# A change to a kernel

A Trainium2 kernel in Tile for eight cores. Each change is traced through the code before it is run; then its result is given, and at the end why.

## The inputs

From the reference program:

~~~python
kernel_name = 'mk_vit_tower_cls_d1_tok_img1024_r4_862aa5'
~~~

The reference program's inputs, by name, type and shape, before any split over the cores:

~~~text
x: bfloat16 [64, 3, 224, 224]
cls_tok: bfloat16 [1, 1, 256]
L0_tok_W_embed: bfloat16 [768, 256]
L0_tok_b_embed: bfloat16 [256]
L0_tok_pos_embed: bfloat16 [1, 196, 256]
L0_attn_W_qkv: bfloat16 [768, 256]
L0_attn_b_qkv: bfloat16 [768]
L0_attn_W_proj: bfloat16 [256, 256]
L0_attn_b_proj: bfloat16 [256]
L0_attn_proj_mat: bfloat16 [64, 16]
L0_ffn_gate_w: bfloat16 [256, 32]
L0_ffn_gate_b: bfloat16 [32]
L0_ffn_w1: bfloat16 [32, 256, 1024]
L0_ffn_b1: bfloat16 [32, 1024]
L0_ffn_w2: bfloat16 [32, 1024, 256]
L0_ffn_b2: bfloat16 [32, 256]
~~~

## The kernel

This version passes the check below. Parts that the changes do not touch are left out, as marked.

~~~python
from contextlib import ExitStack
import numpy as np
import ml_dtypes
import concourse.bass as bass
import concourse.tile as tile
from concourse import mybir
from concourse.replica_groups import get_cc_xor_peer_info
BF = mybir.dt.bfloat16
F32 = mybir.dt.float32
F16 = mybir.dt.float16
U32 = mybir.dt.uint32
ALU = mybir.AluOpType
ACT = mybir.ActivationFunctionType
AX = mybir.AxisListType
NT = 13
TOK = 1576
RPC = 128 * NT
EARLY = 6
CAP = 946
BIG = 100000.0
IMG = 197
ALL8 = ("core_a", "core_b", "hbm")
def input_shard_spec():
    return {
        "x": (ALL8, None, None, None),
        "L0_ffn_w1": (ALL8, None, None),
        "L0_ffn_b1": (ALL8, None),
        "L0_ffn_w2": (ALL8, None, None),
        "L0_ffn_b2": (ALL8, None),
    }
def _pairs():
    res = []
    for i in range(NT):
        n = min(128, TOK - i * 128)
        for b in range(8):
            lo = max(0, b * IMG - i * 128)
            hi = min(n, (b + 1) * IMG - i * 128)
            if hi > lo:
                res.append((i, b, lo, hi))
    return res
def _pack(nc, pool, name, parts, dt, eng):
    arr = np.ascontiguousarray(np.concatenate([p.reshape(128, -1) for p in parts.values()], axis=1))
    d = nc.inline_tensor(arr, name=name + "_c")
    t = pool.tile(list(arr.shape), dt, name=name)
# ... lines 45 to 55 left out
    def __init__(self, banks):
        self.free = {}
        self.busy = {}
        self.banks = {k: [(0.0, b) for b in v] for k, v in banks.items()}
        self.jobs = []
        self.end = 0.0
        self.seq = 0
    def spawn(self, gen, prio, ready=None):
        job = [self.end + 0.2 if ready is None else ready, prio, self.seq, gen, None]
        self.seq += 1
        job[4] = next(gen)
        self.jobs.append(job)
    def alloc(self, kind):
        lst = self.banks[kind]
        k = min(range(len(lst)), key=lambda z: lst[z][0])
        return lst.pop(k)[1]
    def release(self, kind, bank):
        self.banks[kind].append((self.end + 0.15, bank))
    def run(self):
        while self.jobs:
            best = None
            for job in self.jobs:
                eng, cost, kind, cond = job[4]
                if cond is not None and not cond():
                    continue
                start = max(self.free.get(eng, 0.0), job[0])
                if kind is not None:
                    if not self.banks[kind]:
                        continue
                    start = max(start, min(t for t, _ in self.banks[kind]))
                key = (round(start / 0.15), job[1], job[2])
                if best is None or key < best[0]:
                    best = (key, start, job)
            _, start, job = best
            eng, cost = job[4][0], job[4][1]
            self.end = start + cost
            self.free[eng] = self.end
            self.busy[eng] = self.busy.get(eng, 0.0) + cost
            end = self.end
            try:
                job[4] = next(job[3])
                job[0] = end + (0.13 if job[4][0] == eng else 0.2)
            except StopIteration:
                self.jobs.remove(job)
def kernel(tc, ins, outs):
# ... lines 101 to 105 left out
    xg = nc.dram_tensor("xg", [8, RPC, 256], BF)
    rret = nc.dram_tensor("rret", [32 * 1024, 256], BF)
    addd = nc.dram_tensor("addd", [2, IMG, 256], BF)
# ... lines 109 to 128 left out
    def row(v):
        return np.tile(np.asarray(v, np.float32), (128, 1))
    with (
        tc.sbuf_pool(name="const", bufs=1) as cp,
        tc.sbuf_pool(name="big", bufs=1) as bigp,
    ):
        es = ExitStack()
# ... lines 136 to 139 left out
        banks = [psb.tile([128, 512], F32, name=f"bank{j}") for j in range(8)]
        for t in banks:
            nc.vector.memset(t[:], 0.0)
        order = _Order({"m": banks[0:7]})
        kvb = banks[7][:, 0:272].rearrange("p (a b) -> p a b", b=34)
        xs = bigp.tile([97, TOK, 16], BF, name="xs", offset=0)
        we = ep.tile([97, 8, 256], BF, name="we")
        addt = ep.tile([128, NT, 256], BF, name="addt")
        xsi = xs[:, :, :].rearrange("p (b t) x -> p b (t x)", b=8)
        wev = ins["L0_tok_W_embed"].rearrange("(q s m) e -> s q m e", s=2, m=8)
        def load_image(b, parts=(0, 1), engs=None):
            for s in parts:
                for c in range(3):
                    p0 = s * 48 + c * 16
                    src = ins["x"][b, c].rearrange("(h y) w -> y h w", y=16)[:, :, 8 * s : 224]
                    dst = xsi[p0 : p0 + 16, b, 16:].rearrange("p (h w) -> p h w", w=224)[:, :, 0 : 224 - 8 * s]
                    (engs or nc.sync).dma_start(out=dst, in_=src)
        af = addd[:, :, :].rearrange("b t e -> (b t) e")
        def load_add(i):
            n = min(128, TOK - i * 128)
            o = (i * 128) % IMG
            nc.sync.dma_start(out=addt[:n, i, :], in_=af[o : o + n])
# ... lines 162 to 170 left out
        wqn = ep.tile([128, 6, 256], BF, name="wqn")
# ... lines 172 to 176 left out
        pmn = cp.tile([64, 16], BF, name="pmn")
        nc.gpsimd.dma_start(out=pmn[:], in_=ins["L0_attn_proj_mat"][:, :])
        bn = cp.tile([38, 128], BF, name="bn")
        nc.gpsimd.dma_start(out=bn[0:32], in_=ins["L0_ffn_b1"].rearrange("e (f p) -> (e f) p", p=128))
        nc.gpsimd.dma_start(out=bn[32:38], in_=ins["L0_attn_b_qkv"].rearrange("(o p) -> o p", p=128))
        cf = _pack(nc, cp, "cff", {
            "pm4": pm4m, "half": np.stack([np.arange(128) < 64, np.arange(128) >= 64], axis=1).astype(np.float32),
            "vmask": vm, "iota32": row(np.arange(32)), "tokid": tokid_n, "srcoff": row(np.arange(8) * RPC),
            "thr": row(np.tile(np.arange(3) * 128.0 + 640.5, 4)),
            "below": row([1.0 if c < me else 0.0 for me in range(8) for c in range(8)])}, F32, nc.gpsimd)
        bvb = cp.tile([128, 256], BF, name="bvb")
# ... lines 188 to 190 left out
        bpb = cp.tile([128, 256], BF, name="bpb")
        nc.gpsimd.dma_start(out=bpb[:], in_=ins["L0_attn_b_proj"].rearrange("(o e) -> o e", o=1).broadcast_to([128, 256]))
        wpn = ep.tile([128, 2, 256], BF, name="wpn")
        nc.gpsimd.dma_start(out=wpn[:], in_=ins["L0_attn_W_proj"].rearrange("(o p) d -> p o d", p=128))
        gbb = cp.tile([128, 32], BF, name="gbb")
        nc.gpsimd.dma_start(out=gbb[:], in_=ins["L0_ffn_gate_b"].rearrange("(o e) -> o e", o=1).broadcast_to([128, 32]))
        gw = cp.tile([128, 2, 32], BF, name="gw")
# ... lines 198 to 209 left out
        mask = cp.tile([128, 8], F32, name="mask")
        nc.vector.tensor_copy(mask[:], below[:, bass.ds(pid_v * 8, 8)])
        onesm = cp.tile([128, 128], BF, name="onesm")
        nc.vector.memset(onesm[:], 1.0)
        eps4 = cp.tile([128, 1], F32, name="eps4")
        nc.vector.memset(eps4[:], 1e-4)
        eps6 = cp.tile([128, 1], F32, name="eps6")
        nc.vector.memset(eps6[:], 1e-6)
        mhalf = cp.tile([128, 1], F32, name="mhalf")
        nc.vector.memset(mhalf[:], -0.5)
        one1 = cp.tile([128, 1], F32, name="one1")
        nc.vector.memset(one1[:], 1.0)
        warm = cp.tile([128, 1], F32, name="warm")
        nc.scalar.activation(warm[:], eps4[:], ACT.Exp)
        wqT = ep.tile([128, 2, 768], BF, name="wqT")
        wpT = cp.tile([128, 2, 256], BF, name="wpT")
        bT = cp.tile([128, 38], F32, name="bT")
        p4 = cp.tile([128, 2, 256], BF, name="p4")
        pmr = ep.tile([64, 8, 16], BF, name="pmr")
        esel2 = ep.tile([128, 2, 4, 256], BF, name="esel2")
# ... lines 230 to 271 left out
        h2 = cp.tile([128, NT, 256], F32, name="h2")
        h = h2
        qpT = ep.tile([128, 8, RPC], BF, name="qpT")
        attnT = ep.tile([128, 2, RPC], BF, name="attnT")
        xn2 = cp.tile([128, NT, 256], BF, name="xn2")
        mpk = [ep.tile([128, 128], BF, name=f"mpk{i}") for i in range(6)]
        for t in mpk:
            nc.gpsimd.memset(t[:], 0.0)
        kvs = [ep.tile([128, 8, 34], BF, name=f"kvs{i}") for i in range(2)]
        for t in kvs:
            nc.gpsimd.memset(t[:], 0.0)
        vaug = ep.tile([128, len(pairs), 16, 17], BF, name="vaug")
        nc.gpsimd.tensor_copy(vaug[:, :, :, 16], vmask.rearrange("p (k o) -> p k o", o=1).broadcast_to([128, len(pairs), 16]))
        nc.gpsimd.memset(xn2[:, 12, :], 0.0)
        oh = cp.tile([128, 2, NT, 32], BF, name="oh")
        ohs = cp.tile([128, NT, 32], BF, name="ohs")
        mxv = cp.tile([128, NT, 8], F32, name="mxv")
        mxi = cp.tile([128, NT, 8], U32, name="mxi")
        ei = cp.tile([128, NT, 2], F32, name="ei")
# ... lines 291 to 294 left out
        w1s = bigp.tile([128, 4, 2, 1024], BF, name="w1s", offset=0)
        w2s = bigp.tile([128, 4, 8, 256], BF, name="w2s", offset=16384)
        b2b = bigp.tile([128, 4, 256], BF, name="b2b", offset=32768)
        flags = {}
        state = {"done": 0, "ns": 0, "hold": 0}
        def bf_bank(bank):
            return bank[:, :].bitcast(BF)
        def token_gen(i):
# ... lines 303 to 313 left out
            st = wp.tile([128, 6], F32, name="bsta", bufs=6)
            mv = wp.tile([128, 2], F32, name="bmva", bufs=6)
            rs = wp.tile([128, 2], F32, name="brsa", bufs=6)
# ... lines 317 to 325 left out
            xn = wp.tile([128, 256], BF, name="xn", bufs=6)
# ... lines 327 to 334 left out
            xT = wp.tile([128, 2, 128], BF, name="xT", bufs=6)
# ... lines 336 to 345 left out
            qkT = wp.tile([128, 4, 128], BF, name="qkT", bufs=6)
# ... lines 347 to 350 left out
            mx = wp.tile([128, 2, 2, 8], F32, name="mx", bufs=6)
            mp = mpk[i % 6]
            F = {}
            cnt_ = {"red": 0}
            def reduce_gen(kq, r):
                f = F[kq, r]
                yield ("DVE", 0.6, None, None)
                nc.vector.tensor_reduce(mx[:n, r, kq, :], f[:n].rearrange("p (h f) -> p h f", f=64), AX.X, ALU.max)
                cnt_["red"] += 1
                if kq == 0:
                    order.release("m", f)
# ... lines 362 to 382 left out
            mT = wp.tile([128, 128], BF, name="mT", bufs=6)
# ... lines 384 to 386 left out
            kp = wp.tile([128, 8, 128], BF, name="kp", bufs=6)
            parts = {"n": 0}
            def kexp_gen(r, f):
                yield ("ACT", 0.57, None, None)
                nc.scalar.activation(kp[:n, r * 4 : r * 4 + 4, :].rearrange("p a b -> p (a b)"), f[:n], ACT.Exp, bias=eps4[:n])
                order.release("m", f)
                parts["n"] += 1
                if parts["n"] == 2:
                    state["hold"] -= 1
            def qexp_gen(r, f):
                yield ("ACT", 0.57, None, None)
                nc.scalar.activation(qpT[:, r * 4 : r * 4 + 4, t0 : t0 + n],
                                     f[:].rearrange("p (a t) -> p a t", t=128)[:, :, :n], ACT.Exp, bias=eps4[:])
                order.release("m", f)
                flags["q", i] = flags.get(("q", i), 0) + 1
# ... lines 402 to 441 left out
        def bias_gen(i, n):
            yield ("POOL", 0.62, None, None)
            nc.gpsimd.tensor_tensor(h[:n, i, :], h[:n, i, :], bpb[:n], ALU.add)
            flags["h", i] = True
# ... lines 446 to 459 left out
        def image_gen(b, sub, i):
# ... lines 461 to 472 left out
            den = wp.tile([128, 16], F32, name="den", bufs=4)
# ... lines 474 to 477 left out
            a_ = wp.tile([128, 16, 16], BF, name="attn", bufs=3)
# ... lines 479 to 494 left out
        def proj_gen(i):
# ... lines 496 to 504 left out
            st = wp.tile([128, 6], F32, name="bstb", bufs=4)
            mv = wp.tile([128, 2], F32, name="bmvb", bufs=4)
            rs = wp.tile([128, 1], F32, name="brsb", bufs=4)
# ... lines 508 to 514 left out
            xf = wp.tile([128, 256], F32, name="xf", bufs=3)
# ... lines 516 to 521 left out
            xl = wp.tile([128, 256], BF, name="xl", bufs=3)
# ... lines 523 to 532 left out
            if i in sends:
                a, b = sends[i]
                incs.append(cc.remote_dma_broadcast_einops(xgv[:, :, a:b, :], xn2[:, a:b, :], remote_sem=sem[state["ns"]],
                                                           repeat="R p t f -> S R p t f", exact_deps=True))
                state["ns"] += 1
# ... lines 538 to 543 left out
            xt = wp.tile([128, 4, 128], BF, name="xt2", bufs=3)
# ... lines 545 to 551 left out
            lg = wp.tile([128, 32], F32, name="lg", bufs=3)
# ... lines 553 to 569 left out
        acc = cp.tile([128, NT + 1, 32], BF, name="acc")
        nc.gpsimd.memset(acc[:, 0, :], 0.0)
        neg = cp.tile([128, 128], BF, name="neg")
        nc.gpsimd.memset(neg[:], -1.0)
        state["acc"] = 0
        cntall = cp.tile([128, 8, 64], F32, name="cntall")
        maprx = cp.tile([128, 2, 8, 32], F32, name="maprx")
        with tc.collective(replica_groups=[list(range(8))], shared_outs=[xg[:], cntall[:], maprx[:]], sems=7) as cc:
            sem = cc.sems
            xgv = xg[:].rearrange("r (p t) f -> r p t f", p=128)
            sends = {3: (0, 4), 7: (4, 8), 9: (8, 10), 11: (10, 12)}
            incs = []
            with tc.manual_schedule(engines={mybir.EngineType.PE, mybir.EngineType.Activation, mybir.EngineType.DVE, mybir.EngineType.Pool}):
                for i in range(NT):
                    order.spawn(token_gen(i), i, 2.2 * i)
# ... lines 585 to 597 left out
            with tc.manual_schedule(engines={mybir.EngineType.PE, mybir.EngineType.Activation, mybir.EngineType.DVE, mybir.EngineType.Pool}):
# ... lines 599 to 601 left out
                cnt = rp.tile([128, 64], F32, name="cnt")
                nc.vector.tensor_copy(cnt[:], cps[:, 0:64])
                inc = cc.remote_dma_broadcast_einops(cntall[:], cnt[:], remote_sem=sem[5], repeat="R p e -> S p R e")
                cc.wait_inc(sem[5], inc, acquire=[cntall[:]])
                incs.append(cc.remote_dma_broadcast_einops(xgv[:, :, 12:13, :], xn2[:, 12:13, :], remote_sem=sem[4],
                                                           repeat="R p t f -> S R p t f", exact_deps=True))
                for z, inc in enumerate(incs):
                    cc.wait_inc(sem[z], inc, acquire=[xg[:]])
                cnt1 = rp.tile([128, 32], F32, name="cnt1")
                nc.vector.tensor_scalar(cnt1[:], cnt[:, 0:32], -1.0, None, ALU.add)
                ei4 = rp.tile([128, 2, NT], F32, name="ei4")
                nc.vector.tensor_scalar(ei4[:], ei[:].rearrange("p i k -> p k i"), 4.0, None, ALU.mult)
                wk = rp.tile([128, NT, 2], F32, name="wk")
                dl = rp.tile([128, NT], F32, name="dl")
                nc.vector.tensor_tensor(dl[:], mxv[:, :, 1], mxv[:, :, 0], ALU.subtract)
                ex = rp.tile([128, NT], F32, name="ex")
# ... lines 618 to 620 left out
                tmp = rp.tile([128, 2, NT, 32], F32, name="tmp")
                pkl = rp.tile([128, 2, NT], F32, name="pkl")
                pk = rp.tile([128, 2, NT], F32, name="pk")
                nc.vector.tensor_tensor(tmp[:], pps[:, 0 : NT * 32].rearrange("p (o i e) -> p o i e", o=1, e=32).broadcast_to([128, 2, NT, 32]), oh[:], ALU.mult)
                nc.vector.tensor_reduce(pkl[:], tmp[:], AX.X, ALU.add)
                pks = rp.tile([128, 2, NT], F32, name="pks")
                nc.vector.tensor_copy(pks[:, :, 0:EARLY], pkl[:, :, 0:EARLY])
                nc.vector.tensor_scalar(pks[:, :, EARLY:NT], pkl[:, :, EARLY:NT], -1.0, None, ALU.mult)
                t1 = rp.tile([128, 4, 64], F32, name="t1")
                t2 = rp.tile([128, 2, 64], F32, name="t2")
                t3 = rp.tile([128, 2, 32], F32, name="t3")
                tot = rp.tile([128, 32], F32, name="tot")
                top = rp.tile([128, 32], F32, name="top")
# ... lines 634 to 640 left out
                base = rp.tile([128, 2, 32], F32, name="base")
                tb = rp.tile([128, 32], F32, name="tb")
                ww = rp.tile([128, 2, 32], F32, name="ww")
# ... lines 644 to 653 left out
                slot = rp.tile([128, 2, NT], F32, name="slot")
                pos = rp.tile([128, 2, NT], F32, name="pos")
                drop = rp.tile([128, 2, NT], F32, name="drop")
                hi_ = rp.tile([128, 2, NT], F32, name="hi_")
                lo_ = rp.tile([128, 2, NT], F32, name="lo_")
                eh = rp.tile([128, 2, NT], F32, name="eh")
# ... lines 660 to 670 left out
                nlo = rp.tile([128, 2, NT], F32, name="nlo")
# ... lines 672 to 674 left out
                for z in range(2 * NT):
                    k, i = z // NT, z % NT
                    A = mp.tile([128, 128], F16, name="A", bufs=26)
                    (nc.gpsimd if z % 3 == 1 else nc.vector).tensor_scalar(A[:], iotaa, eh[:, k, i : i + 1], tokid[:, i : i + 1], ALU.is_equal, ALU.mult)
                    B = mp.tile([128, 256], F16, name="B", bufs=26)
                    if z % 13 in (2, 5, 8, 11):
                        D = mp.tile([128, 256], F16, name="D", bufs=10)
# ... lines 682 to 689 left out
                mapl = rp.tile([128, 32, 4, 2], F32, name="mapl")
                nc.vector.tensor_copy(mapl[:, :, :, 0], mps[:, 0:128].rearrange("p (e j) -> p e j", j=4))
                nc.scalar.copy(mapl[:, :, :, 1], mps2[:, 0:128].rearrange("p (e j) -> p e j", j=4))
                inc = cc.remote_dma_broadcast_einops(maprx[:, 0], mapl[:].rearrange("p (s e) j h -> p s (e j h)", s=8), remote_sem=sem[6],
                                                     rearrange="R p S f -> S p R f")
                cc.wait_inc(sem[6], inc, acquire=[maprx[:, 0]])
        es4.close()
        mw = es3.enter_context(tc.sbuf_pool(name="moew", bufs=2))
        fin = rp.tile([128, 7, NT, 256], BF, name="fin")
        with tc.collective(replica_groups=[list(range(8))], shared_outs=[rret[:], fin[:]], sems=15) as cc:
            sem = cc.sems
            nc.vector.scalar_tensor_tensor(maprx[:, 1], maprx[:, 0], 0.5, srcoff.rearrange("p (c o) -> p c o", o=1).broadcast_to([128, 8, 32]),
                                           ALU.is_gt, ALU.mult)
            gs = rp.tile([128, 32], F32, name="gs")
            nc.vector.tensor_reduce(gs[:], maprx[:].rearrange("p z c f -> p f (z c)"), AX.X, ALU.add)
            gidx = rp.tile([128, 32], U32, name="gidx")
# ... lines 706 to 709 left out
            kept = rp.tile([128, 4], F32, name="kept")
            wid = rp.tile([128, 4, 5], U32, name="wid")
            wf = rp.tile([128, 4, 5], F32, name="wf")
            nc.vector.tensor_copy(kept[:], tot[:, bass.ds(pid_v * 4, 4)])
            nc.vector.tensor_scalar(wf[:, :, 0], kept[:], -320.0, 16.0, ALU.add, ALU.max)
            nc.vector.tensor_scalar(wf[:, :, 0], wf[:, :, 0], 320.0, None, ALU.min)
            nc.vector.tensor_scalar(wf[:, :, 1], kept[:], -640.0, 16.0, ALU.add, ALU.max)
            nc.vector.tensor_tensor(wf[:, :, 2:5], kept[:].rearrange("p (e o) -> p e o", o=1).broadcast_to([128, 4, 3]),
                                    thr.rearrange("p (e a) -> p e a", a=3), ALU.is_gt)
            nc.vector.tensor_scalar(wf[:, :, 2:5], wf[:, :, 2:5], 240.0, 16.0, ALU.mult, ALU.add)
            nc.vector.tensor_copy(wid[:], wf[:])
            jf = rp.tile([128, 2, NT], F32, name="jf")
            rk = rp.tile([128, 2, NT], F32, name="rk")
            late = rp.tile([128, 2, NT], F32, name="late")
            ridx = rp.tile([128, 2, NT], U32, name="ridx")
            ridl = rp.tile([128, 2, NT], U32, name="ridl")
            nlate = rp.tile([128, 1], F32, name="nlate")
            nlb = rp.tile([128, 1], BF, name="nlb")
            redo = rp.tile([128, 1], U32, name="redo")
            xgf = xg[:].rearrange("r t f -> (r t) f")
            order = _Order({"m": banks2})
            tiles = ((0, 5), (5, 8))
            def groups(p, e):
                if p == 0:
                    return [(0, 128, None), (128, 384, None), (384, 640, None)] if e == 0 else [(0, 320, None), (320, 640, 5 * e)]
                return [(0, 306, 5 * e + 1)]
            ready = {}
            def gather_gen(m):
                p, e, a = jobs[m]
                xe = mw.tile([128, 256], BF, name="xe", bufs=18)
                yield ("POOL", 0.97, None, lambda: m < 18 or ready.get(("x",) + jobs[m - 18]))
                nc.gpsimd.indirect_dma_start(
                    out=xe[:], out_offset=None, in_=xgf,
                    in_offset=bass.IndirectOffsetOnAxis(ap=gidx[:, e * 8 + a : e * 8 + a + 1], axis=0))
                if a == tiles[p][0]:
                    n = 640 - 256 * p
                    state2[p, e] = (mw.tile([128, 2, n], BF, name=f"xeT{p}", bufs=2), mw.tile([128, 8, n], BF, name=f"hT{p}", bufs=2))
                order.spawn(xt_gen(p, e, a, xe, state2[p, e][0]), 4 * p + e, order.end + 2.3)
                if a == tiles[p][0]:
                    for g in range(len(groups(p, e))):
                        order.spawn(w1_gen(p, e, g, *state2[p, e]), 4 * p + e + 0.1 * (g + 1))
                if m < 31:
                    order.spawn(gather_gen(m + 1), 4 * p + e, order.end)
            def xt_gen(p, e, a, xe, xeT):
                yield ("PE", 0.12, "m", lambda: e < 2 or ready.get(("w1", p, e - 2)))
                bk = order.alloc("m")
                tp = bf_bank(bk)
                for k in range(2):
                    nc.tensor.transpose(tp[:, k * 128 : k * 128 + 128], xe[:, k * 128 : k * 128 + 128], ident)
                yield ("DVE", 0.2, None, None)
                a0 = (a - tiles[p][0]) * 128
                nc.vector.tensor_copy(xeT[:, :, a0 : a0 + 128], tp[:, 0:256].rearrange("p (k t) -> p k t", k=2))
                order.release("m", bk)
                ready["x", p, e, a] = True
            def w1_gen(p, e, g, xeT, hT):
                c0, c1, reg = groups(p, e)[g]
                b0 = tiles[p][0]
                need = range(b0 + c0 // 128, b0 + (c1 + 127) // 128)
                dyn = (lambda ap: ap) if reg is None else (lambda ap: ap.shape_from_register(nc.tensor.shape_register(reg)))
                for f in range(8):
                    yield ("PE", 0.0009 * (c1 - c0), "m", lambda: all(ready.get(("x", p, e, a)) for a in need) and (e < 2 or ready.get(("w2", p, e - 2))) and (reg is None or ready.get(("r", e))))
                    hp = order.alloc("m")
                    for k in range(2):
                        nc.tensor.matmul(dyn(hp[:, 0 : c1 - c0]), lhsT=w1s[:, e, k, f * 128 : f * 128 + 128],
                                         rhs=dyn(xeT[:, k, c0:c1]), start=(k == 0), stop=(k == 1))
                    order.spawn(gelu_gen(p, e, g, f, hp, hT), 4 * p + e)
                if c1 == 640 or p:
                    ready["w1", p, e] = True
            def gelu_gen(p, e, g, f, hp, hT):
                c0, c1 = (0, 384) if p else groups(p, e)[g][0:2]
                yield ("ACT", 0.15 + 0.00083 * (c1 - c0), None, None)
                nc.scalar.activation(hT[:, f, c0:c1], hp[:, 0 : c1 - c0], ACT.Gelu, bias=bT[:, e * 8 + f : e * 8 + f + 1])
                order.release("m", hp)
                ready["h", p, e, g] = ready.get(("h", p, e, g), 0) + 1
                if ready["h", p, e, g] == 8:
                    ready["c", p, e] = 384 if p else c1
                if ready["h", p, e, g] == 8 and g == 0:
                    order.spawn(w2_gen(p, e, hT), 4 * p + e)
            def w2_gen(p, e, hT):
                ye = mw.tile([128, 5 - 2 * p, 256], BF, name=f"ye{p}", bufs=2)
                for a in range(*tiles[p]):
                    yield ("PE", 0.86, "m", lambda: ready.get(("c", p, e), 0) >= (a + 1 - tiles[p][0]) * 128)
                    yp = order.alloc("m")
                    dyn = (lambda ap: ap.shape_from_register(nc.tensor.shape_register(5 * e + a - 3))) if p else (lambda ap: ap)
                    a0 = (a - tiles[p][0]) * 128
                    for f in range(8):
                        nc.tensor.matmul(dyn(yp[:, 0:256]), lhsT=hT[:, f, a0 : a0 + 128],
                                         rhs=dyn(w2s[:, e, f, :]), start=(f == 0), stop=(f == 7))
                    order.spawn(out_gen(p, e, a, yp, ye), 4 * p + e)
                ready["w2", p, e] = True
            def width_gen(e):
                yield ("PE", 2.0, None, None)
                _, vals = nc.values_load_multi_w_load_instructions(wid[0:1, e, :], engines=(mybir.EngineType.PE,), min_val=16, max_val=512,
                    skip_runtime_bounds_check_because="the widths are clamped to 16..320 where they are computed")
                for j0, j1 in ((0, 4), (4, 5)):
                    nc.tensor.move_shape([nc.tensor.shape_register(5 * e + j) for j in range(j0, j1)],
                                         [[(1, vals[j]), (1, 1), (1, 1), (1, 1)] for j in range(j0, j1)])
                ready["r", e] = True
            rinc = {}
            def out_gen(p, e, a, yp, ye):
                yield ("DVE", 0.34, None, None)
                nc.vector.tensor_tensor(ye[:, a - tiles[p][0], :], yp[:, 0:256], b2b[:, e, :], ALU.add)
                order.release("m", yp)
                ready["s", p, e] = ready.get(("s", p, e), 0) + 1
                if a in (1, 4, 6, 7):
                    order.spawn(back_gen(p, e, {1: 0, 4: 2, 6: 5, 7: 7}[a], a + 1, ye), -1)
            def back_gen(p, e, a0, a1, ye):
                yield ("POOL", 0.3, None, None)
                n = 640 - 256 * p
                r0 = p * 32 * 640 + 8 * e * n
                b0 = tiles[p][0]
                m = CAP - 896 if a0 == 7 else 128
                dst = rret[r0 : r0 + 8 * n].rearrange("(j a p) f -> j p a f", j=8, p=128)[:, :m, a0 - b0 : a1 - b0, :]
                rinc[p, e] = rinc.get((p, e), 0) + cc.remote_dma_broadcast_einops(
                    dst, ye[:m, a0 - b0 : a1 - b0, :], remote_sem=sem[4 * p + e], repeat="R p a f -> S R p a f", exact_deps=True)
                if p == 0 and e == 3 and a1 == 5:
                    for z in range(4):
                        cc.wait_inc(sem[z], rinc[0, z], acquire=[rret[z * 8 * 640 : (z + 1) * 8 * 640, :]])
                if p == 1 and e == 1 and a1 == 8:
                    order.spawn(early_gen(0, 7), 20)
                if p == 1 and e == 3 and a1 == 8:
                    order.spawn(early_gen(7, 2 * EARLY), 20)
                    order.spawn(add_gen(), 21, order.end + 9.0)
            def early_gen(lo, hi):
                for m in range(lo, hi):
                    i, k = m // 2, m % 2
                    yield ("POOL", 0.97, None, lambda: ready.get("zero") == 2 and ready.get("ridx"))
                    nc.gpsimd.indirect_dma_start(
                        out=ys[:, k, i, :], out_offset=None, in_=rret[0 : 32 * 640, :],
                        in_offset=bass.IndirectOffsetOnAxis(ap=ridx[:, k, i : i + 1], axis=0), bounds_check=32 * 640 - 1, oob_is_err=False)
            def add_gen():
                for i in range(EARLY):
                    yield ("DVE", 0.9, None, lambda: ready.get(("s", 1, 3)) == 3)
                    add(i)
            def add(i):
                n = min(128, TOK - i * 128)
                for k in range(2):
                    nc.vector.scalar_tensor_tensor(h2[:n, i, :] if k == 0 else ys[:n, 1, i, :], ys[:n, k, i, :], wk[:n, i, k : k + 1],
                                                   h2[:n, i, :], ALU.mult, ALU.add)
            def late_gen():
                yield ("DVE", 0.2, None, None)
                nc.vector.tensor_scalar(jf[:], ei4[:], 0.0625, -0.375, ALU.mult, ALU.add)
                yield ("DVE", 0.2, None, None)
                nc.vector.tensor_scalar(jf[:], jf[:], 12582912.0, -12582912.0, ALU.add, ALU.add)
                yield ("DVE", 0.2, None, None)
                nc.vector.tensor_scalar(jf[:], jf[:], -31.0, None, ALU.mult)
                yield ("DVE", 0.2, None, None)
                nc.vector.scalar_tensor_tensor(jf[:], ei4[:], 2.0, jf[:], ALU.mult, ALU.add)
                yield ("DVE", 0.2, None, None)
                nc.vector.scalar_tensor_tensor(rk[:], jf[:], 640.0, slot[:], ALU.mult, ALU.add)
                yield ("DVE", 0.2, None, None)
                nc.vector.tensor_scalar(late[:], slot[:], 639.5, None, ALU.is_gt)
                yield ("DVE", 0.2, None, None)
                nc.vector.tensor_scalar(jf[:], jf[:], -256.0, 32.0 * 640.0 - 640.0, ALU.mult, ALU.add)
                yield ("DVE", 0.2, None, None)
                nc.vector.tensor_tensor(jf[:], jf[:], late[:], ALU.mult)
                yield ("DVE", 0.2, None, None)
                nc.vector.tensor_tensor(rk[:], rk[:], jf[:], ALU.add)
                yield ("DVE", 0.2, None, None)
                nc.vector.tensor_scalar(jf[:], drop[:], BIG / 1024.0, None, ALU.mult)
                yield ("DVE", 0.2, None, None)
                nc.vector.tensor_tensor(rk[:], rk[:], jf[:], ALU.max)
                yield ("DVE", 0.2, None, None)
                nc.vector.tensor_copy(ridx[:], rk[:])
                yield ("DVE", 0.2, None, None)
                nc.vector.tensor_scalar(jf[:], late[:], -BIG, BIG, ALU.mult, ALU.add)
                yield ("DVE", 0.2, None, None)
                nc.vector.tensor_tensor(rk[:], rk[:], jf[:], ALU.add)
                yield ("DVE", 0.2, None, None)
                nc.vector.tensor_copy(ridl[:], rk[:])
                ready["ridx"] = True
                yield ("DVE", 0.2, None, None)
                nc.vector.scalar_tensor_tensor(jf[:], drop[:], -1.0, late[:], ALU.mult, ALU.add)
                yield ("DVE", 0.2, None, None)
                nc.vector.tensor_scalar(jf[:], jf[:], 0.0, None, ALU.max)
                yield ("DVE", 0.2, None, None)
                nc.vector.tensor_reduce(nlate[:], jf[:, :, 0:EARLY], AX.XY, ALU.add)
                yield ("DVE", 0.2, None, None)
                nc.vector.tensor_copy(nlb[:], nlate[:])
                yield ("PE", 0.1, "m", None)
                bk = order.alloc("m")
                nc.tensor.matmul(bk[:, 0:1], lhsT=onesm[:], rhs=nlb[:], start=True, stop=True)
                yield ("DVE", 0.2, None, None)
                nc.vector.tensor_copy(redo[:], bk[:, 0:1])
                order.release("m", bk)
            ys = bigp.tile([128, 2, NT, 256], BF, name="ys", offset=34816)
            def zero_gen():
                for k in range(2):
                    yield ("DVE", 1.8, None, None)
                    nc.vector.memset(ys[:, k], 0.0)
                    ready["zero"] = ready.get("zero", 0) + 1
            state2 = {}
            jobs = [(p, e, a) for p in range(2) for e in range(4) for a in range(*tiles[p])]
            with tc.manual_schedule(engines={mybir.EngineType.PE, mybir.EngineType.Activation, mybir.EngineType.DVE, mybir.EngineType.Pool}):
                order.spawn(gather_gen(0), 0, 0.0)
                for e in range(4):
                    order.spawn(width_gen(e), 0, (0.0, 2.0, 20.0, 26.0)[e])
                order.spawn(zero_gen(), 19, 20.0)
                order.spawn(late_gen(), 0, 9.0)
                order.run()
            print("ORDER2", order.free, order.busy)
            for e in range(4):
                r0 = 32 * 640 + e * 8 * 384
                cc.wait_inc(sem[4 + e], rinc[1, e], acquire=[rret[r0 : r0 + 8 * 384, :]])
            rrf = rret[:]
            of = out.rearrange("b t e -> (b t) e")
            SP = mybir.EngineType.SP
            def fetch(i, k, late_only=False):
                n = min(128, TOK - i * 128)
                nc.gpsimd.indirect_dma_start(
                    out=ys[:n, k, i, :], out_offset=None, in_=rrf,
                    in_offset=bass.IndirectOffsetOnAxis(ap=(ridl if late_only else ridx)[:n, k, i : i + 1], axis=0), bounds_check=32 * 1024 - 1, oob_is_err=False)
            with tc.manual_schedule(engines={mybir.EngineType.Pool, mybir.EngineType.DVE}):
                again = nc.values_load(redo[0:1, 0:1], engines=(mybir.EngineType.Pool, mybir.EngineType.DVE), min_val=0, max_val=128 * 2 * EARLY)
                with tc.If(again > 0):
                    for i in range(EARLY):
                        nc.vector.memset(ys[:, :, i, :], 0.0)
                        fetch(i, 0, late_only=True)
                        fetch(i, 1)
                        add(i)
                for what, a, b, z in (("send", 0, 2, 0), ("fetch", 6, 8, 0), ("send", 2, 6, 1), ("fetch", 8, 10, 0), ("add", 6, 8, 0), ("send", 6, 8, 2),
                                      ("fetch", 10, 12, 0), ("add", 8, 10, 0), ("send", 8, 10, 3), ("fetch", 12, 13, 0), ("add", 10, 12, 0),
                                      ("send", 10, 12, 4), ("add", 12, 13, 0), ("send", 12, 13, 5)):
                    if what == "fetch":
                        for i in range(a, b):
                            fetch(i, 0)
                            fetch(i, 1)
                    elif what == "add":
                        for i in range(a, b):
                            add(i)
                    else:
                        for arm in tc.SwitchCoreId([mybir.EngineType.Pool, SP], n=128):
                            r = arm.logical % 8
                            if r:
                                peer = get_cc_xor_peer_info(arm.logical, r)
                                cc.remote_dma(fin[:, r - 1, a:b, :], ys[:, 1, a:b, :], remote_sem=sem[8 + z],
                                              pid=peer.peer_pid, routing_id=peer.peer_routing_id, dma_engine_mask=peer.peer_dma_mask)
                                continue
                            total = 0
                            for q in range(1, 8):
                                total += bin(get_cc_xor_peer_info(arm.logical + q, q).peer_dma_mask).count("1")
                            cc.wait_inc(sem[8 + z], total, acquire=[fin[:, :, a:b, :]])
                            for t in range(a, b):
                                m = min(128, TOK - t * 128)
                                nc.sync.dma_start(out=of[t * 128 : t * 128 + m], in_=ys[:m, 1, t, :])
                                nc.sync.dma_start(out=of.rearrange("(c t) f -> t c f", c=8)[t * 128 : t * 128 + m, 1:8, :],
                                                  in_=fin[:m, :, t, :])
        es3.close()
        es2.close()
~~~

## The check

Each version is built for the chip and then run in the instruction-level simulator with its race detector on. The run must end, and the outputs must be finite and agree with the reference within bounds. A version can fail by a data race, a semaphore race, a deadlock, NaN or inf, wrong values, a read of memory that it has not written, or a refusal by the build. The simulator fills memory that was never written with NaN and refuses most reads of bytes that still belong to an earlier tile. Tile gives a tile its slot at its first write; tiles of one tag take their slots in the order in which the code first writes them, while other ready work may be reordered; a deadlock over slots is found when the kernel is built. The race detector takes semaphore waits and drains, with what follows from them, as order. Queue order serves between TensorE's matmuls and transposes, except in the row-tile case below; on another engine it does not order a compute instruction's write after an earlier compute instruction's read, whatever the distance. It also counts as data races, when nothing orders them, two engines on one PSUM bank and 32-partition quadrant, reads included; two matmuls from different row tiles of one tiling mode into one bank and quadrant; and two Pool instructions in which different Q7 cores both read or both write the same 16 partitions, the cores being counted from each operand's start partition. A wait on an engine's compute instruction covers its earlier compute instructions. Most reads of SBUF or PSUM bytes last written under another tensor's name are refused, padding included.

## Change 1, to the kernel above

~~~diff
--- before.py
+++ after.py
@@ -908,9 +908,6 @@
                 order.spawn(late_gen(), 0, 9.0)
                 order.run()
             print("ORDER2", order.free, order.busy)
-            for e in range(4):
-                r0 = 32 * 640 + e * 8 * 384
-                cc.wait_inc(sem[4 + e], rinc[1, e], acquire=[rret[r0 : r0 + 8 * 384, :]])
             rrf = rret[:]
             of = out.rearrange("b t e -> (b t) e")
             SP = mybir.EngineType.SP
@@ -921,13 +918,20 @@
                     in_offset=bass.IndirectOffsetOnAxis(ap=(ridl if late_only else ridx)[:n, k, i : i + 1], axis=0), bounds_check=32 * 1024 - 1, oob_is_err=False)
             with tc.manual_schedule(engines={mybir.EngineType.Pool, mybir.EngineType.DVE}):
                 again = nc.values_load(redo[0:1, 0:1], engines=(mybir.EngineType.Pool, mybir.EngineType.DVE), min_val=0, max_val=128 * 2 * EARLY)
-                with tc.If(again > 0):
+                def last_arrivals():
+                    for e in range(4):
+                        r0 = 32 * 640 + e * 8 * 384
+                        cc.wait_inc(sem[4 + e], rinc[1, e], acquire=[rret[r0 : r0 + 8 * 384, :]])
+                with tc.If(again > 0) as branch:
+                    last_arrivals()
                     for i in range(EARLY):
                         nc.vector.memset(ys[:, :, i, :], 0.0)
                         fetch(i, 0, late_only=True)
                         fetch(i, 1)
                         add(i)
-                for what, a, b, z in (("send", 0, 2, 0), ("fetch", 6, 8, 0), ("send", 2, 6, 1), ("fetch", 8, 10, 0), ("add", 6, 8, 0), ("send", 6, 8, 2),
+                with branch.Else():
+                    last_arrivals()
+                for what, a, b, z in (("send", 0, 3, 0), ("send", 3, 6, 1), ("fetch", 6, 8, 0), ("fetch", 8, 10, 0), ("add", 6, 8, 0), ("send", 6, 8, 2),
                                       ("fetch", 10, 12, 0), ("add", 8, 10, 0), ("send", 8, 10, 3), ("fetch", 12, 13, 0), ("add", 10, 12, 0),
                                       ("send", 10, 12, 4), ("add", 12, 13, 0), ("send", 12, 13, 5)):
                     if what == "fetch":
~~~

### Trace

1. Hunks.
- Hunk 1 removes four `cc.wait_inc(sem[4 + e], rinc[1, e], acquire=[...])` calls over rret rows 20480 to 32767. They stood before the manual schedule of the tail.
- Hunk 2a adds `last_arrivals()` with the same four calls, made first in `tc.If(again > 0) as branch`.
- Hunk 2b adds `with branch.Else():` with the same call.
- Hunk 2c changes the tail list: sends (0,2) and (2,6) become (0,3) and (3,6), on z = 0 and 1, and both now precede `("fetch", 6, 8, 0)`. It touches ys, fin, `sem[8]` and `sem[9]`.

2. Hunk 1: which reads relied on the removed waits? `early_gen` reads `rret[0 : 32 * 640, :]`, and `back_gen` acquires that half with `cc.wait_inc(sem[z], rinc[0, z], ...)`. With z = 0 to 3 the rows are z*5120 to (z+1)*5120, so 0 to 20479 in all. The early fetches never needed the removed waits.
The readers of the second half are the `fetch` calls, whose source is `rrf`, the whole of rret. The first are in the If body and the others are in the tail list. Between the removed position and the If stand only name bindings, the definition of `fetch` and `nc.values_load(redo[0:1, 0:1], ...)`. The load reads redo, which `late_gen` writes with `nc.vector.tensor_copy(redo[:], bk[:, 0:1])`. Nothing there reads rret.

3. Hunk 2a, region check. For e = 0, r0 = 20480 and the range ends at 23552. For e = 1 it is 23552 to 26624, and for e = 3 it is 29696 to 32768. The four ranges end at `32*1024` exactly. `back_gen` for p = 1 writes from r0 = 20480 + 8*e*384, the same block, and signals `sem[4*p + e]` = `sem[4 + e]`. `rinc[1, e]` is complete: for p = 1 the values a = 6 and a = 7 spawn `back_gen` with a0 = 5 and 7, and `order.run()` has finished tracing both before the closure is called. Semaphores, counts and rows agree with the removed lines.

4. Does a fetch in the taken branch precede a wait? `last_arrivals()` is the first statement of the body. For i = 0 the memset writes `ys[:, :, 0, :]`, then `fetch(0, 0, late_only=True)` reads through ridl, then `fetch(0, 1)` uses ridx, then `add(0)` runs. Each fetch reads rret after the acquiring waits in trace order, and `acquire=[rret[...]]` names the bytes read, so Tile has a dependency to draw. The last trip, i = 5, has the same shape. The DVE memset touches ys only and need not await arrivals.

5. Can a path reach the tail fetches without the waits? With again = 0 the If body is skipped and the Else body runs `last_arrivals()`. With again above 0 the If body runs it. Exactly one arm executes, so each `sem[4 + e]` is met by one wait on each core. `with branch.Else():` directly follows the If body as the construct requires; the helper's definition stands before the If. The path question is answered by `with branch.Else():` holding the same call.

6. Could two traced waits on one semaphore make the second expect twice the count? Each call passes `rinc[1, e]` explicitly, a count for that event. The source of `wait_inc` is not printed, so its bookkeeping cannot be read. Printed lines give partial evidence: `for arm in tc.SwitchCoreId([...], n=128)` traces a wait on `sem[8 + z]` in each arm with `arm.logical % 8 == 0`, if it yields one arm for each of the 128 ids. Waits inside mutually exclusive arms on one semaphore thus seem an existing use. No printed line shows a cumulative target, so a hang here remains a possibility, not a finding.

7. On which engine does the wait sit, and does that engine hold `again`? The value is loaded with `engines=(mybir.EngineType.Pool, mybir.EngineType.DVE)`. In `back_gen` the job is declared `("POOL", 0.3, None, None)` and issues `cc.wait_inc` among its Pool work, which suggests Pool. A wait placed on SP would need the condition on an engine without the register, and the build would complain. The printed lines favour Pool, where the taken branch already has `indirect_dma_start`. This is not fully closed by a printed line.

8. Ordering inside the added body on Pool: the four waits are followed in the If by fetches, and in the Else by nothing. After the join comes the send switch, also on Pool and SP. The Trainium skill's DMA page says that a DMA reading what an earlier DMA wrote needs the first one's completion semaphore to be awaited before issue. Here that is `sem[4 + e]` at its full count, awaited before the fetch is issued, so the rule is kept.

9. Hunk 2c, the new sends. First entry: a = 0, b = 3, z = 0. A core with r = 3 sends `ys[:, 1, 0:3, :]` to `fin[:, 2, 0:3, :]`, shape [128, 3, 256] on both sides. Second entry: 3 to 6 on z = 1, the same shape. Are rows 0 to 5 final by then? `add_gen` runs `add(0)` to `add(5)`, whose k = 1 pass writes `ys[:n, 1, i, :]`, and the If body repeats it if needed. All of that precedes the sends in trace order, and the sends read those bytes, so a dependency to the DVE write exists. `n` is 128 for i below 12, so no row is partial.

10. Receiver: `cc.wait_inc(sem[8 + z], total, acquire=[fin[:, :, a:b, :]])`. For z = 0 it acquires columns 0 to 2, and the output loop reads t = 0, 1, 2. For z = 1 it is 3 to 5. `total` counts DMA-mask bits, which do not depend on b - a. The remaining entries keep 6 to 8 on z = 2, 8 to 10 on z = 3, 10 to 12 on z = 4 and 12 to 13 on z = 5. Every t in 0 to 12 is sent once, and `sem[8]` to `sem[13]` lie under `sems=15`.

11. Is there a cycle now that two sends precede the fetch of 6 to 8? The receiving core waits on `sem[8]` and `sem[9]` before its own later fetches. The senders' arms are `remote_dma` followed by `continue`, with no wait on the receiver. Their rows 0 to 5 need phase-one arrivals and, through the If/Else, the phase-two arrivals. Each core issues its phase-two returns in the earlier `order.run()` section, before any tail wait. No core's arrivals depend on the receiver's tail, so no cycle forms.

12. Are later fetches still ahead of their adds? The order is fetch 6-8, fetch 8-10, add 6-8, send 6-8, fetch 10-12, add 8-10, send 8-10, fetch 12-13, add 10-12, send 10-12, add 12-13, send 12-13. Each add follows its fetch, and each send follows its add. The fetch of columns 6 and 7 writes ys slices disjoint from the columns 0 to 5 being sent, so the reorder adds no overlap.

13. Weighing. No printed line yields a race, a wrong value or an unwritten read. The residual risk is unseen handling of `wait_inc` in paired branches: a hang by doubled counts, or a build refusal over the engine. The riskiest new access is the tail `fetch(6, 0)` reading rret's second half after a conditional wait, and `with branch.Else():` with its `last_arrivals()` covers it. The forecast is that the version should pass.

Verdict before the run: it passes the check (chance of passing: 70 in 100).

### Result

The version passed the check.

## Why change 1 passed

A near version failed with a data race:

~~~text
concourse.bass_interp.WorkerRaceCondition: Worker process crashed during simulation: 1 (exit code 1), 2 (exit code 1), 3 (exit code 1), 4 (exit code 1), 6 (exit code 1), 7 (exit code 1)
Worker 1 raised bass_rust.RaceCondition: Multi-core race on rret: prior op issued by core 7, current op issued by core 0 (detected on core 0)
READ(rret) without proper synchronization with prior op WRITE(rret) that updates collective_12_88 to 28, but this READ only waited on collective_12_88 >= 0. The current op is SDMA packet #58 on SWDGE queue 0 (qPoolDynamic) engine 0.
[cut]
~~~

From that version to this one:

~~~diff
--- before.py
+++ after.py
@@ -919,8 +919,10 @@
             with tc.manual_schedule(engines={mybir.EngineType.Pool, mybir.EngineType.DVE}):
                 again = nc.values_load(redo[0:1, 0:1], engines=(mybir.EngineType.Pool, mybir.EngineType.DVE), min_val=0, max_val=128 * 2 * EARLY)
-                with tc.If(again > 0):
+                def last_arrivals():
                     for e in range(4):
                         r0 = 32 * 640 + e * 8 * 384
                         cc.wait_inc(sem[4 + e], rinc[1, e], acquire=[rret[r0 : r0 + 8 * 384, :]])
+                with tc.If(again > 0) as branch:
+                    last_arrivals()
                     for i in range(EARLY):
                         nc.vector.memset(ys[:, :, i, :], 0.0)
@@ -928,4 +930,6 @@
                         fetch(i, 1)
                         add(i)
+                with branch.Else():
+                    last_arrivals()
                 for what, a, b, z in (("send", 0, 3, 0), ("send", 3, 6, 1), ("fetch", 6, 8, 0), ("fetch", 8, 10, 0), ("add", 6, 8, 0), ("send", 6, 8, 2),
                                       ("fetch", 10, 12, 0), ("add", 8, 10, 0), ("send", 8, 10, 3), ("fetch", 12, 13, 0), ("add", 10, 12, 0),
~~~

The fragile access is `fetch(6, 0)` after the join. Its source is `rrf`, all of rret, whose rows 20480 to 32767 arrive from peers on `sem[4 + e]`. The old four calls stood ahead of both paths. The change moves them into `last_arrivals()`, called in the If body and again under `with branch.Else():`.

The deciding rule is a settled fact of the tools: `cc.wait_inc` as called here executes nothing and makes this core's later accesses of the acquired bytes wait for the count. The Else call is what announces that count where `again` is 0.

The near version lacked exactly that arm. Its message shows a READ of rret on core 0 that "only waited on collective_12_88 >= 0" against a remote write from core 7 raising it to 28. The reader is a packet on the Pool DMA queue, likely a tail fetch on the skipped path; the message does not name it. Where arms announce different counts, a reader after their join waits for the largest, and the join pads the others up to it. Padding is no arrival, and it did not order this READ, which by the message waited for none of core 7's increments.

Both arms here announce the same `rinc[1, e]`, so a reader after the join waits for it. Sending ys columns 2 to 5 earlier reads no rret bytes. The DMA page also demands a completion wait before a dependent DMA; neither version was run on a chip.

The trace in hindsight. Step 5 decided it, by finding the same call in both arms. It is wrong that each semaphore "is met by one wait on each core": nothing executes; later readers of rret wait. Steps 7 and 8 share this: "favour Pool" and "the four waits are followed in the If by fetches" treat declarations as Pool instructions. Step 11: the receiving core "waits on `sem[8]` and `sem[9]` before its own later fetches" is false, since the acquire names only fin, which the fetches do not touch. Its "through the If/Else, the phase-two arrivals" is false for the Else arm, where rows 0 to 5 come from `rret[0 : 32 * 640, :]`. Step 6's doubled count and step 7's refusal, both guesses about the builder, are settled by the pass.

To carry over. When `cc.wait_inc` moves from straight-line code into a `tc.If`, check that the other path announces the same count for the same acquired bytes before any read after the join.
